# A change to a kernel

A Trainium2 kernel in Tile for eight cores. Each change is traced through the code before it is run; then its result is given, and at the end why.

## The inputs

From the reference program:

~~~python
kernel_name = 'mk_xattn_ffn_d2_seqx_r8_610894'
~~~

The reference program's inputs, by name, type and shape, before any split over the cores:

~~~text
x: bfloat16 [32, 128, 128]
ctx_1024: bfloat16 [32, 128, 128]
L0_xattn_Wq: bfloat16 [128, 128]
L0_xattn_bq: bfloat16 [128]
L0_xattn_Wk: bfloat16 [128, 128]
L0_xattn_bk: bfloat16 [128]
L0_xattn_Wv: bfloat16 [128, 128]
L0_xattn_bv: bfloat16 [128]
L0_xattn_Wo: bfloat16 [128, 128]
L0_xattn_bo: bfloat16 [128]
L0_ffn_gate_w: bfloat16 [8, 128]
L0_ffn_gate_b: bfloat16 [8]
L0_ffn_up_w: bfloat16 [8, 408, 128]
L0_ffn_up_b: bfloat16 [8, 408]
L0_ffn_gp_w: bfloat16 [8, 408, 128]
L0_ffn_gp_b: bfloat16 [8, 408]
L0_ffn_down_w: bfloat16 [8, 128, 408]
L0_ffn_down_b: bfloat16 [8, 128]
L1_xattn_Wq: bfloat16 [128, 128]
L1_xattn_bq: bfloat16 [128]
L1_xattn_Wk: bfloat16 [128, 128]
L1_xattn_bk: bfloat16 [128]
L1_xattn_Wv: bfloat16 [128, 128]
L1_xattn_bv: bfloat16 [128]
L1_xattn_Wo: bfloat16 [128, 128]
L1_xattn_bo: bfloat16 [128]
L1_ffn_wg: bfloat16 [8, 128]
L1_ffn_w1: bfloat16 [8, 256, 128]
L1_ffn_w3: bfloat16 [8, 256, 128]
L1_ffn_w2: bfloat16 [8, 128, 256]
~~~

## The kernel

This version passes the check below. Lines that stand in the diff are not repeated here, as marked.

~~~python
from contextlib import ExitStack
from concourse import mybir
from concourse.masks import make_identity
AF = mybir.ActivationFunctionType
OP = mybir.AluOpType
AX = mybir.AxisListType
ET = mybir.EngineType
BF = mybir.dt.bfloat16
FH = mybir.dt.float16
F32 = mybir.dt.float32
I32 = mybir.dt.int32
SH = ("core_a", "core_b", "hbm")
GROUPS = [list(range(8))]
EPS = 1e-5
QUAD_MAX = (10.9**2 * 128 / 144, 60.0**2 * 8 / 144)
SCALE = (1.0 / 128**0.5, 8.0**-0.5)
def input_shard_spec():
    s3 = (SH, None, None)
    return {
        "x": s3,
        "ctx_1024": s3,
        "L0_ffn_up_w": s3,
        "L0_ffn_gp_w": s3,
        "L0_ffn_down_w": s3,
        "L0_ffn_up_b": (SH, None),
        "L0_ffn_gp_b": (SH, None),
        "L1_ffn_w1": s3,
        "L1_ffn_w3": s3,
        "L1_ffn_w2": s3,
    }
def kernel(tc, ins, outs):
    nc = tc.nc
    out = outs[0] if hasattr(outs[0], "rearrange") else outs[0][:]
    ins = {k: v[:] if v.__class__.__name__ != "AP" else v for k, v in ins.items()}
    V, S, G, T = nc.vector, nc.scalar, nc.gpsimd, nc.tensor
    with ExitStack() as es:
        sb = es.enter_context(tc.sbuf_pool(name="sb", bufs=1))
        wk = es.enter_context(tc.sbuf_pool(name="wk", bufs=2))
        ps = es.enter_context(tc.psum_pool(name="ps", bufs=1))
        def big(shape=(128, 512), dtype=F32):
            return ps.tile(list(shape), dtype, tag="big", name="big", bufs=4)
        def yt(shape=(128, 512), dtype=F32):
            return ps.tile(list(shape), dtype, tag="y", name="y", bufs=2)
        def misc(shape=(128, 512), dtype=F32):
            return ps.tile(list(shape), dtype, tag="m", name="m", bufs=2)
        def scopy(o, i):
# ... lines 47 to 98 stand in the diff
            ld(nc.sync, brow[:, 4 + i, :], wname(1, "b" + n).unsqueeze(0))
# ... lines 100 to 135 stand in the diff
        GB = sb.tile([128, 8, 768], BF, name="GB")
        oall = sb.tile([128, 2, 8, 256], BF, name="oall")
        cc = es.enter_context(
            tc.collective(
                replica_groups=GROUPS, shared_outs=[GA[:], GB[:], oall[:, 0], oall[:, 1]], sems=4
            )
        )
        def allgather(k, dst, src):
            inc = cc.remote_dma_broadcast_einops(dst, src, remote_sem=cc.sems[k], repeat="R p f -> S p R f")
# ... lines 145 to 272 stand in the diff
                    op0=OP.subtract, op1=OP.mult,
                )
        def weigh(po, o):
            rd = wk.tile([128, 2, 16, 1], F32, name="rd")
            V.reciprocal(out=rd[:], in_=po[:, :, :, 8:9])
            V.tensor_tensor(
                out=o[:].rearrange("p b (h d) -> p (b h) d", d=8),
                in0=po[:, :, :, 0:8].rearrange("p b h d -> p (b h) d"),
# ... lines 281 to 342 stand in the diff
                po = yt((128, 2, 16, 9))
                for b in range(2):
                    kb = (2 * h + b) * 128
                    for s in range(4):
                        sc = big((128, 4, 128))
                        for j in range(4):
                            mm(
                                sc[:, j, :], qm[32 * s : 32 * s + 32, j, b, :],
                                KT[l][32 * s : 32 * s + 32, kb : kb + 128],
                            )
                        mx = wk.tile([128, 4, 1], F32, name="smx")
                        V.tensor_reduce(out=mx[:], in_=sc[:], axis=AX.X, op=OP.max)
                        d = wk.tile([128, 4, 128], F32, name="sd")
                        V.tensor_tensor(out=d[:], in0=sc[:], in1=mx[:].broadcast_to([128, 4, 128]), op=OP.subtract)
                        e = wk.tile([128, 4, 128], BF, name="se")
                        S.activation(out=e[:], in_=d[:], func=AF.Exp, scale=SCALE[l])
                        pt = misc((128, 1024), BF)
                        for j in range(4):
                            T.transpose(pt[:, j * 128 : j * 128 + 128], e[:, j, :], ident[:])
                        vcopy(PT[:, b, 4 * s : 4 * s + 4, :].rearrange("p h q -> p (h q)"), pt[:, 0:512])
# ... lines 363 to 398 stand in the diff
            for t in range(2):
                V.max(out=mx[:, t, :], in_=lg[:, t, :])
            mid = wk.tile([128, 2, 1], F32, name="mid")
            V.tensor_tensor(out=mid[:], in0=mx[:, :, 0:1], in1=mx[:, :, 1:2], op=OP.add)
            d = wk.tile([128, 2, 8], F32, name="gd")
# ... lines 404 to 422 stand in the diff
                for c, (hh, w) in enumerate(parts[e]):
                    for t in range(2):
                        mm(y[:, e, t, :], hh[:, t * 128 : t * 128 + 128], w, e == 0 and c == 0 and t == 0, c == n - 1)
            if last is None:
# ... lines 427 to 433 stand in the diff
                    G.tensor_tensor(out=acc[:], in0=acc[:], in1=yw[:, e], op=OP.add)
            else:
                for t in range(2):
# ... lines 437 to 564 stand in the diff
~~~

## The check

Each version is built for the chip and then run in the instruction-level simulator with its race detector on. The run must end, and the outputs must be finite and agree with the reference within bounds. A version can fail by a data race, a semaphore race, a deadlock, NaN or inf, wrong values, a read of memory that it has not written, or a refusal by the build. The simulator fills memory that was never written with NaN and refuses most reads of bytes that still belong to an earlier tile. Tile gives a tile its slot at its first write; tiles of one tag take their slots in the order in which the code first writes them, while other ready work may be reordered; a deadlock over slots is found when the kernel is built.

## Change 1, to the kernel above

~~~diff
--- before.py
+++ after.py
@@ -47,52 +47,60 @@
             S.activation(out=o, in_=i, func=AF.Identity)
         def vcopy(o, i):
             V.tensor_copy(out=o, in_=i)
+        id32 = sb.tile([128, 128], F32, name="id32")
+        make_identity(nc, id32[:])
+        nhalf = sb.tile([128, 2], F32, name="nhalf")
+        G.memset(nhalf[:], -0.5)
+        warm = sb.tile([128, 1], F32, name="warm")
+        V.memset(warm[:], 0.0)
+        one127 = sb.tile([1, 128], BF, name="one127")
+        V.memset(one127[:], 0.0)
+        V.memset(one127[:, 127:128], 1.0)
+        ones = sb.tile([1, 128], BF, name="ones")
+        V.memset(ones[:], 1.0)
+        lft = sb.tile([32, 2, 128], BF, name="lft")
+        V.memset(lft[:], 0.0)
+        erow = sb.tile([1, 2, 416], BF, name="erow")
+        V.memset(erow[:, :, 408:416], 0.0)
         ctx = sb.tile([128, 2, 256], BF, name="ctx")
         x_sb = sb.tile([128, 2, 256], BF, name="x_sb")
         wall = sb.tile([128, 8, 128], BF, name="wall")
         brow = sb.tile([1, 8, 128], BF, name="brow")
-        erow = sb.tile([1, 2, 416], BF, name="erow")
         grow = sb.tile([1, 8], BF, name="grow")
         gnat = sb.tile([8, 2, 128], BF, name="gnat")
         gpn = sb.tile([128, 3, 128], BF, name="gpn")
         upn = sb.tile([128, 3, 128], BF, name="upn")
-        lft = sb.tile([32, 2, 128], BF, name="lft")
         dn = sb.tile([128, 408], BF, name="dn")
         dbr = sb.tile([8, 128], BF, name="dbr")
         w1n = sb.tile([128, 2, 128], BF, name="w1n")
         w3n = sb.tile([128, 2, 128], BF, name="w3n")
         w2n = sb.tile([128, 256], BF, name="w2n")
-        V.memset(lft[:], 0.0)
-        V.memset(erow[:], 0.0)
         def ld(eng, dst, src):
             eng.dma_start(out=dst, in_=src)
         def wname(l, n):
             return ins[f"L{l}_xattn_{n}"]
         def half_view(ap):
             return ap.rearrange("b s d -> (b s d)").rearrange("(h p f) -> p h f", h=2, p=128)
-        id32 = sb.tile([128, 128], F32, name="id32")
-        make_identity(nc, id32[:])
-        nhalf = sb.tile([128, 2], F32, name="nhalf")
-        G.memset(nhalf[:], -0.5)
         ld(nc.scalar, x_sb[:], half_view(ins["x"]))
         ld(nc.sync, ctx[:], half_view(ins["ctx_1024"]))
         ld(nc.scalar, wall[:, 0, :], wname(0, "Wq"))
         ld(nc.sync, wall[:, 1, :], wname(0, "Wk"))
-        for i in range(2):
-            ld(nc.gpsimd, brow[:, i, :], wname(0, "b" + "qk"[i]).unsqueeze(0))
+        ld(nc.gpsimd, brow[:, 0, :], wname(0, "bq").unsqueeze(0))
+        ld(nc.gpsimd, brow[:, 1, :], wname(0, "bk").unsqueeze(0))
+        ld(nc.scalar, wall[:, 2, :], wname(0, "Wv"))
         ld(nc.sync, gpn[:], ins["L0_ffn_gp_w"][0, 0:384, :].rearrange("(c p) d -> p c d", p=128))
         ld(nc.scalar, upn[:], ins["L0_ffn_up_w"][0, 0:384, :].rearrange("(c p) d -> p c d", p=128))
-        ld(nc.gpsimd, erow[:, 0, 0:408], ins["L0_ffn_gp_b"])
-        ld(nc.gpsimd, erow[:, 1, 0:408], ins["L0_ffn_up_b"])
-        ld(nc.sync, wall[:, 2, :], wname(0, "Wv"))
-        ld(nc.gpsimd, brow[:, 2, :], wname(0, "bv").unsqueeze(0))
+        ld(nc.sync, dn[:], ins["L0_ffn_down_w"][0])
         ld(nc.sync, lft[0:24, 0, :], ins["L0_ffn_gp_w"][0, 384:408, :])
         ld(nc.sync, lft[0:24, 1, :], ins["L0_ffn_up_w"][0, 384:408, :])
-        ld(nc.sync, dn[:], ins["L0_ffn_down_w"][0])
+        ld(nc.gpsimd, brow[:, 2, :], wname(0, "bv").unsqueeze(0))
+        ld(nc.sync, erow[:, 0, 0:408], ins["L0_ffn_gp_b"])
+        ld(nc.sync, erow[:, 1, 0:408], ins["L0_ffn_up_b"])
         ld(nc.sync, wall[:, 3, :], wname(0, "Wo"))
-        ld(nc.gpsimd, brow[:, 3, :], wname(0, "bo").unsqueeze(0))
+        ld(nc.sync, brow[:, 3, :], wname(0, "bo").unsqueeze(0))
         ld(nc.sync, gnat[:, 0, :], ins["L0_ffn_gate_w"])
         ld(nc.sync, grow[:], ins["L0_ffn_gate_b"].unsqueeze(0))
+        ld(nc.sync, dbr[:], ins["L0_ffn_down_b"])
         for i, n in enumerate("qkvo"):
             ld(nc.sync, wall[:, 4 + i, :], wname(1, "W" + n))
         for i, n in enumerate("qkvo"):
@@ -100,36 +108,25 @@
         ld(nc.sync, w1n[:], ins["L1_ffn_w1"][0].rearrange("(c p) d -> p c d", p=128))
         ld(nc.sync, w3n[:], ins["L1_ffn_w3"][0].rearrange("(c p) d -> p c d", p=128))
         ld(nc.sync, w2n[:], ins["L1_ffn_w2"][0])
-        ld(nc.sync, dbr[:], ins["L0_ffn_down_b"])
         ld(nc.sync, gnat[:, 1, :], ins["L1_ffn_wg"])
-        warm = sb.tile([128, 1], F32, name="warm")
-        V.memset(warm[:], 0.0)
         S.activation(out=warm[:], in_=warm[:], func=AF.Exp)
-        ident = sb.tile([128, 128], BF, name="ident")
-        V.tensor_copy(out=ident[:], in_=id32[:])
-        idh = sb.tile([128, 128], FH, name="idh")
-        G.tensor_copy(out=idh[:], in_=id32[:])
-        nident = sb.tile([128, 128], BF, name="nident")
-        V.tensor_scalar(out=nident[:], in0=id32[:], scalar1=-1.0, scalar2=None, op0=OP.mult)
-        blk = sb.tile([128, 16], F32, name="blk")
-        V.tensor_reduce(out=blk[:], in_=id32[:].rearrange("p (h d) -> p h d", d=8), axis=AX.X, op=OP.add)
-        strip4 = sb.tile([128, 4], F32, name="strip4")
-        V.tensor_reduce(out=strip4[:], in_=id32[:].rearrange("p (s r) -> p s r", s=4), axis=AX.X, op=OP.add)
         cmask = sb.tile([128, 4, 128], FH, name="cmask")
         V.memset(cmask[:], 0.0)
         for j in range(4):
             V.memset(cmask[:, j, :].rearrange("p (s j d) -> p s j d", s=4, j=4)[:, :, j, :], 1.0)
-        one127 = sb.tile([1, 128], BF, name="one127")
-        V.memset(one127[:], 0.0)
-        V.memset(one127[:, 127:128], 1.0)
-        ones = sb.tile([1, 512], BF, name="ones")
-        V.memset(ones[:], 1.0)
+        ident = sb.tile([128, 128], BF, name="ident")
+        V.tensor_copy(out=ident[:], in_=id32[:])
+        nident = sb.tile([128, 128], BF, name="nident")
+        V.tensor_scalar(out=nident[:], in0=id32[:], scalar1=-1.0, scalar2=None, op0=OP.mult)
+        idh = sb.tile([128, 128], FH, name="idh")
+        V.tensor_copy(out=idh[:], in_=id32[:])
+        blk = sb.tile([128, 16], F32, name="blk")
+        strip4 = sb.tile([128, 4], F32, name="strip4")
         xnA = [[sb.tile([128, 2, 128], FH, name=f"xnA{l}{h}") for h in range(2)] for l in range(2)]
         xnF = [[sb.tile([128, 2, 128], F32, name=f"xnF{l}{h}") for h in range(2)] for l in range(2)]
         for h in range(2):
             G.memset(xnA[0][h][:, :, 127:128], 1.0)
-            G.memset(xnA[1][h][:, :, 127:128], 1.0)
-            G.memset(xnF[0][h][:, :, 127:128], 1.0)
+        VA = [sb.tile([128, 4, 16, 9], FH, name=f"VA{l}") for l in range(2)]
         WA = sb.tile([128, 1344], FH, name="WA")
         WB = sb.tile([128, 768], BF, name="WB")
         GA = sb.tile([128, 8, 1344], FH, name="GA")
@@ -145,128 +142,178 @@
             cc.wait_inc(cc.sems[k], inc, acquire=[dst])
         def mm(o, l, r, start=True, stop=True):
             T.matmul(o, lhsT=l, rhs=r, start=start, stop=stop, skip_group_check=True)
+        def run(gen):
+            for _ in gen:
+                pass
+        bg = []
+        def tick(n=1):
+            for _ in range(n):
+                while bg:
+                    try:
+                        next(bg[0])
+                        break
+                    except StopIteration:
+                        bg.pop(0)
+        def flush(gen):
+            while any(b is gen for b in bg):
+                tick()
         def tr_centred(o, w, k, start):
             mm(o, w, ident[0:k, 0:k], start, False)
             mm(o, w[:, 127:128].broadcast_to([k, 128]), nident[0:k, 0:k], False, False)
         ctxT = sb.tile([128, 512], BF, name="ctxT")
-        pc = misc((128, 1024), BF)
-        for h in range(2):
-            for i in range(2):
-                o = (2 * h + i) * 128
-                T.transpose(pc[:, o : o + 128], ctx[:, h, i * 128 : i * 128 + 128], ident[:])
-        for h in range(2):
-            (scopy if h else vcopy)(
-                ctxT[:, h * 256 : h * 256 + 256].rearrange("p (b i q) -> p i b q", b=2, i=2),
-                pc[:, h * 256 : h * 256 + 256].rearrange("p (i b q) -> p i b q", b=2, i=2),
-            )
-        wT, WqM, KT, VA, unsafe, wo32 = [], [], [], [], [], None
-        def prep_qk(l):
-            wt = sb.tile([128, 3, 128], BF, name=f"wT{l}")
-            p = big((128, 4, 128))
-            mm(p[:, 3, :], one127[:], brow[:, 4 * l, :], True, False)
-            for i in range(2):
-                mm(p[:, i, :], wall[:, 4 * l + i, :], ident[:], False, False)
+        def prep_ctx():
+            pc = misc((128, 1024), BF)
+            for h in range(2):
+                for i in range(2):
+                    o = (2 * h + i) * 128
+                    T.transpose(pc[:, o : o + 128], ctx[:, h, i * 128 : i * 128 + 128], ident[:])
+            for h in range(2):
+                (scopy if h else vcopy)(
+                    ctxT[:, h * 256 : h * 256 + 256].rearrange("p (b i q) -> p i b q", b=2, i=2),
+                    pc[:, h * 256 : h * 256 + 256].rearrange("p (i b q) -> p i b q", b=2, i=2),
+                )
+        wT = [sb.tile([128, 3, 128], BF, name=f"wT{l}") for l in range(2)]
+        WqM = [sb.tile([128, 4, 128], FH, name=f"WqM{l}") for l in range(2)]
+        KT = [sb.tile([128, 512], FH, name=f"KT{l}") for l in range(2)]
+        woT = [sb.tile([128, 128], (F32, FH)[l], name=f"woT{l}") for l in range(2)]
+        fl = [sb.tile([1, 1], I32, name=f"fl{l}") for l in range(2)]
+        gateT = sb.tile([128, 2, 8], F32, name="gateT")
+        def prep_qk(l, alloc):
+            p = alloc((128, 4, 128))
+            for i in (1, 0):
+                mm(p[:, i, :], wall[:, 4 * l + i, :], ident[:], i == 1, False)
             tr_centred(p[:, 3, :], wall[:, 4 * l, :], 128, False)
-            wqm = sb.tile([128, 4, 128], FH, name=f"WqM{l}")
-            scopy(wt[:, 0:2, :], p[:, 0:2, :])
+            mm(p[:, 3, :], one127[:], brow[:, 4 * l, :], False, False)
+            yield
+            scopy(wT[l][:, 0:2, :], p[:, 0:2, :])
             V.tensor_tensor(
-                out=wqm[:], in0=p[:, 3:4, :].broadcast_to([128, 4, 128]), in1=cmask[:], op=OP.mult
-            )
-            pk = big()
-            mm(pk[:], brow[:, 4 * l + 1, :], ones[:], True, False)
-            mm(pk[:], wt[:, 1, :], ctxT[:], False, True)
-            kt = sb.tile([128, 512], FH, name=f"KT{l}")
-            vcopy(kt[:], pk[:])
-            wT.append(wt), WqM.append(wqm), KT.append(kt)
-        def prep_v(l):
+                out=WqM[l][:], in0=p[:, 3:4, :].broadcast_to([128, 4, 128]), in1=cmask[:], op=OP.mult
+            )
+            yield
+            pk = alloc()
+            mm(pk[:], brow[:, 4 * l + 1, :], ones[:, 0:1].broadcast_to([1, 512]), True, False)
+            mm(pk[:], wT[l][:, 1, :], ctxT[:], False, True)
+            yield
+            scopy(KT[l][:], pk[:])
+        def prep_v(l, alloc):
             p = misc((128, 128))
             mm(p[:], wall[:, 4 * l + 2, :], ident[:])
-            scopy(wT[l][:, 2, :], p[:])
-            p = big((128, 4, 128))
-            mm(p[:], ones[:, 0:128], brow[:, 4 * l + 2 : 4 * l + 3, :].broadcast_to([1, 4, 128]), True, False)
+            yield
+            vcopy(wT[l][:, 2, :], p[:])
+            V.memset(VA[l][:, :, :, 8:9], 1.0)
+            yield
+            p = alloc((128, 4, 128))
+            mm(p[:], ones[:], brow[:, 4 * l + 2 : 4 * l + 3, :].broadcast_to([1, 4, 128]), True, False)
             for b in range(4):
                 mm(p[:, b, :], ctxT[:, b * 128 : (b + 1) * 128], wT[l][:, 2, :], False, True)
-            va = sb.tile([128, 4, 16, 9], FH, name=f"VA{l}")
-            V.memset(va[:], 1.0)
-            vcopy(va[:, :, :, 0:8], p[:].rearrange("p b (h d) -> p b h d", d=8))
-            VA.append(va)
+            yield
+            vcopy(VA[l][:, :, :, 0:8], p[:].rearrange("p b (h d) -> p b h d", d=8))
         def prep_o(l):
             p = misc((128, 128))
             mm(p[:], wall[:, 4 * l + 3, :], ident[:])
-            t = sb.tile([128, 128], (F32, FH)[l], name=f"woT{l}")
-            vcopy(t[:], p[:])
-            return t
+            yield
+            vcopy(woT[l][:], p[:])
         def guard(l):
             k32 = wk.tile([128, 512], F32, name="k32")
             G.tensor_copy(out=k32[:], in_=KT[l][:])
             b16 = wk.tile([1, 128], BF, name="b16")
             V.tensor_scalar(out=b16[:], in0=brow[:, 4 * l, :], scalar1=1.0 / 16, scalar2=None, op0=OP.mult)
+            if l == 0:
+                V.tensor_reduce(out=blk[:], in_=id32[:].rearrange("p (h d) -> p h d", d=8), axis=AX.X, op=OP.add)
+            yield
             p = misc((128, 128))
             mm(p[:], brow[:, 4 * l, :], b16[:], True, False)
             mm(p[:], wT[l][:, 0, :], wT[l][:, 0, :], False, True)
+            yield
             g = wk.tile([128, 16, 8], F32, name="gq")
             V.tensor_tensor(
                 out=g[:], in0=p[:].rearrange("p (h d) -> p h d", d=8),
                 in1=blk[:].unsqueeze(2).broadcast_to([128, 16, 8]), op=OP.mult,
             )
-            u = yt()
+            yield
+            u = misc()
             mm(u[:], g[:].rearrange("p h d -> p (h d)"), k32[:])
+            yield
             prod = wk.tile([128, 512], F32, name="prod")
             V.tensor_tensor(out=prod[:], in0=u[:], in1=k32[:], op=OP.mult)
-            r = yt()
+            yield
+            r = misc()
             mm(r[0:16, :], blk[:], prod[:])
+            yield
             qm = wk.tile([16, 1], F32, name="qm")
             V.tensor_reduce(out=qm[:], in_=r[0:16, :], axis=AX.X, op=OP.max)
+            yield
             p = misc((128, 128))
             mm(p[0:1, 0:16], qm[:], id32[0:16, 0:16])
+            yield
             q1 = wk.tile([1, 1], F32, name="q1")
             V.tensor_reduce(out=q1[:], in_=p[0:1, 0:16], axis=AX.X, op=OP.max)
-            fl = sb.tile([1, 1], I32, name=f"fl{l}")
-            V.tensor_scalar(out=fl[:], in0=q1[:], scalar1=QUAD_MAX[l], scalar2=None, op0=OP.is_le)
-            unsafe.append(fl)
+            V.tensor_scalar(out=fl[l][:], in0=q1[:], scalar1=QUAD_MAX[l], scalar2=None, op0=OP.is_le)
         def prep_experts0():
-            for k, nat in ((0, gpn), (1, upn)):
-                p = big()
-                mm(p[:, 0:416], one127[:], erow[:, k, :], True, False)
-                for c in range(3):
-                    tr_centred(p[:, c * 128 : (c + 1) * 128], nat[:, c, :], 128, False)
-                tr_centred(p[:, 384:416], lft[:, k, :], 32, False)
-                (scopy if k else vcopy)(WA[:, 416 * k : 416 * k + 416], p[:, 0:416])
             dl = sb.tile([128, 4, 32], BF, name="dl")
             V.memset(dl[:], 0.0)
+            for k, nat in ((0, gpn), (1, upn)):
+                p = misc()
+                for c in range(3):
+                    tr_centred(p[:, c * 128 : (c + 1) * 128], nat[:, c, :], 128, c == 0)
+                    if c == 1:
+                        yield
+                tr_centred(p[:, 384:416], lft[:, k, :], 32, False)
+                mm(p[:, 0:416], one127[:], erow[:, k, :], False, False)
+                yield
+                vcopy(WA[:, 416 * k : 416 * k + 416], p[:, 0:416])
             vcopy(dl[:, :, 0:24], dn[:, 384:408].unsqueeze(1).broadcast_to([128, 4, 24]))
-            p = big()
+            p = misc()
             for c in range(3):
                 mm(p[:, c * 128 : (c + 1) * 128], dn[:, c * 128 : (c + 1) * 128], ident[:])
             mm(p[:, 384:512], dl[:].rearrange("p a b -> p (a b)"), ident[:])
-            scopy(WA[:, 832:1344], p[:])
+            yield
+            vcopy(WA[:, 832:1344], p[:])
             allgather(0, GA[:], WA[:])
         def prep_experts1():
-            p = big()
+            p = misc()
             for i, w in enumerate((w1n[:, 0, :], w1n[:, 1, :], w3n[:, 0, :], w3n[:, 1, :])):
                 mm(p[:, i * 128 : (i + 1) * 128], w, ident[:])
+            yield
             vcopy(WB[:, 0:512], p[:])
-            p = big()
+            yield
+            p = misc()
             for i in range(2):
                 mm(p[:, i * 128 : (i + 1) * 128], w2n[:, i * 128 : (i + 1) * 128], ident[:])
+            yield
             vcopy(WB[:, 512:768], p[:, 0:256])
             allgather(1, GB[:], WB[:])
-        gateT = sb.tile([128, 2, 8], F32, name="gateT")
         def prep_gates():
             p = misc((128, 16))
-            mm(p[:, 0:8], one127[:], grow[:], True, False)
-            tr_centred(p[:, 0:8], gnat[:, 0, :], 8, False)
+            tr_centred(p[:, 0:8], gnat[:, 0, :], 8, True)
+            mm(p[:, 0:8], one127[:], grow[:], False, False)
             mm(p[:, 8:16], gnat[:, 1, :], ident[0:8, 0:8], False, True)
+            yield
             vcopy(gateT[:].rearrange("p a b -> p (a b)"), p[:])
+            for h in range(2):
+                G.memset(xnA[1][h][:, :, 127:128], 1.0)
+                G.memset(xnF[0][h][:, :, 127:128], 1.0)
+        GL = sb.tile([128, 2, 8, 32], FH, name="GL")
+        DLM = sb.tile([128, 8, 128], FH, name="DLM")
+        def leftovers():
+            V.tensor_reduce(out=strip4[:], in_=id32[:].rearrange("p (s r) -> p s r", s=4), axis=AX.X, op=OP.add)
+            for k in range(2):
+                G.tensor_copy(out=GL[:, k, :, :], in_=GA[:, :, 384 + 416 * k : 416 + 416 * k])
+            for e in range(8):
+                G.tensor_scalar(
+                    out=DLM[:, e, :], in0=GA[:, e, 1216:1344], scalar1=strip4[:, e % 4 : e % 4 + 1], scalar2=1.0,
+                    op0=OP.mult, op1=OP.mult,
+                )
         def layernorm(xin, xn, cols):
-            mv = wk.tile([128, 2, 2], F32, name="ln_mv")
+            mv = wk.tile([128, 2, 2], F32, name="ln_mv", bufs=3)
             for t in range(2):
                 st = wk.tile([128, 6], F32, name="ln_st", bufs=4)
                 V.bn_stats(out=st[:], in_=xin[:, t, :])
                 V.bn_aggr(out=mv[:, t, :], in_=st[:])
-            rstd = wk.tile([128, 2], F32, name="ln_rstd")
+            rstd = wk.tile([128, 2], F32, name="ln_rstd", bufs=3)
             G.tensor_scalar(out=rstd[:], in0=mv[:, :, 1], scalar1=EPS, scalar2=0.0, op0=OP.add, op1=OP.add)
             G.tensor_tensor(out=rstd[:], in0=rstd[:], in1=nhalf[:], op=OP.pow)
+            yield
             for t in range(2):
                 V.tensor_scalar(
                     out=xn[:, t, 0:cols], in0=xin[:, t, 0:cols], scalar1=mv[:, t, 0:1], scalar2=rstd[:, t : t + 1],
@@ -281,62 +328,38 @@
                 in1=rd[:].rearrange("p b h o -> p (b h) o").broadcast_to([128, 32, 8]),
                 op=OP.mult,
             )
-        def queries(l, h, xin):
+        QM = [[sb.tile([128, 4, 2, 128], FH, name=f"QM{l}{h}") for h in range(2)] for l in range(2)]
+        def queries(l, h, xin, alloc):
             xn = xnA[l][h]
-            layernorm(xin, xn, 127)
+            yield from layernorm(xin, xn, 127)
+            yield
             p = misc((128, 1024), FH)
             for t in range(2):
                 T.transpose(p[:, t * 128 : t * 128 + 128], xn[:, t, :], idh[:])
+            yield
             xT = wk.tile([128, 2, 128], FH, name="xT")
             vcopy(
                 xT[:].rearrange("p b (i q) -> p i b q", i=2),
                 p[:, 0:256].rearrange("p (i b q) -> p i b q", i=2, b=2),
             )
             xT = xT[:].rearrange("p b q -> p (b q)")
-            qm = sb.tile([128, 4, 2, 128], FH, name=f"QM{l}{h}")
+            yield
             for jj in range(2):
-                p = big((128, 2, 256))
+                p = alloc((128, 2, 256))
                 for j in range(2):
                     mm(p[:, j, :], WqM[l][:, 2 * jj + j, :], xT)
+                yield
                 (vcopy if jj else scopy)(
-                    qm[:, 2 * jj : 2 * jj + 2, :, :].rearrange("p j b q -> p j (b q)"), p[:]
+                    QM[l][h][:, 2 * jj : 2 * jj + 2, :, :].rearrange("p j b q -> p j (b q)"), p[:]
                 )
-            return qm
-        def attend(l, h, b, qm, po):
-            PT = wk.tile([128, 16, 128], (FH, BF)[l], name=f"PT{l}")
-            kb = (2 * h + b) * 128
-            for s in range(4):
-                sc = big()
-                mm(sc[:], KT[l][32 * s : 32 * s + 32, kb : kb + 128], qm[32 * s : 32 * s + 32, :, b, :])
-                S.activation(
-                    out=PT[:, 4 * s : 4 * s + 4, :].rearrange("p h q -> p (h q)"), in_=sc[:], func=AF.Exp,
-                    scale=SCALE[l],
+        flags = {}
+        def flag(l):
+            if l not in flags:
+                flags[l] = nc.values_load(
+                    fl[l][:], engines=[ET.PE, ET.DVE, ET.Activation], min_val=0, max_val=1,
+                    skip_runtime_bounds_check_because="is_le writes 0 or 1",
                 )
-                for hd in range(4 * s, 4 * s + 4):
-                    mm(po[:, b, hd, :], PT[:, hd, :], VA[l][:, 2 * h + b, hd, :])
-        def attention(l, xin, fill):
-            res = []
-            for h in range(2):
-                if h == 0:
-                    qm = queries(l, 0, xin[0])
-                    po = yt((128, 2, 16, 9))
-                    fill[0]()
-                    attend(l, 0, 0, qm, po)
-                    fill[1]()
-                    attend(l, 0, 1, qm, po)
-                    qm2 = queries(l, 1, xin[1])
-                    po2 = yt((128, 2, 16, 9))
-                    attend(l, 1, 0, qm2, po2)
-                    fill[2]()
-                else:
-                    attend(l, 1, 1, qm2, po2)
-                    yield res[0]
-                    qm, po = qm2, po2
-                o = sb.tile([128, 2, 128], (F32, FH)[l], name=f"o{l}{h}")
-                weigh(po, o)
-                attention_slow(l, h, qm, o)
-                res.append(project(l, h, o, xin[h], wo[l]))
-            yield res[1]
+            return flags[l]
         def attention_slow(l, h, qm, o):
             with tc.If(flag(l) < 1):
                 PT = wk.tile([128, 2, 16, 128], BF, name="PS")
@@ -363,36 +386,76 @@
                     for hd in range(16):
                         mm(po[:, b, hd, :], PT[:, b, hd, :], VA[l][:, 2 * h + b, hd, :])
                 weigh(po, o)
-        def project(l, h, o, xin, wo):
+        def attention(l, hooks):
+            o = [sb.tile([128, 2, 128], (F32, FH)[l], name=f"o{l}{h}") for h in range(2)]
+            po, pts, todo = [None, None], {}, []
+            tiles = [(h, b, s) for h in range(2) for b in range(2) for s in range(4)]
+            def values(h, b, s):
+                for j, hd in enumerate(range(4 * s, 4 * s + 4)):
+                    mm(po[h][:, b, hd, :], pts[h, b][:, hd, :], VA[l][:, 2 * h + b, hd, :])
+                if (b, s) == (1, 3):
+                    weigh(po[h], o[h])
+            for i, (h, b, s) in enumerate(tiles):
+                if (b, s) == (0, 0):
+                    po[h] = yt((128, 2, 16, 9))
+                if s == 0:
+                    pts[h, b] = wk.tile([128, 16, 128], (FH, BF)[l], name=f"PT{l}")
+                kb = (2 * h + b) * 128
+                sc = big()
+                mm(sc[:], KT[l][32 * s : 32 * s + 32, kb : kb + 128], QM[l][h][32 * s : 32 * s + 32, :, b, :])
+                S.activation(
+                    out=pts[h, b][:, 4 * s : 4 * s + 4, :].rearrange("p h q -> p (h q)"), in_=sc[:], func=AF.Exp,
+                    scale=SCALE[l],
+                )
+                if i:
+                    values(*tiles[i - 1])
+                if i == 9:
+                    attention_slow(l, 0, QM[l][0], o[0])
+                if i in hooks:
+                    hooks[i](o)
+                tick(2)
+            values(*tiles[-1])
+            attention_slow(l, 1, QM[l][1], o[1])
+            return o
+        xa = {}
+        x16 = [[sb.tile([128, 256], FH, name=f"x16{l}{h}") for h in range(2)] for l in range(2)]
+        comb = [[sb.tile([128, 2, 8], F32, name=f"comb{l}{h}") for h in range(2)] for l in range(2)]
+        acc0 = [sb.tile([128, 2, 128], F32, name=f"acc0{h}") for h in range(2)]
+        def chain(l, h, o, xin):
             dt = (F32, FH)[l]
             p = misc((128, 512) if l == 0 else (128, 1024), dt)
             for b in range(2):
                 T.transpose(p[:, b * 128 : b * 128 + 128], o[:, b, :], (id32, idh)[l][:])
+            yield
             oT = wk.tile([128, 2, 128], dt, name=f"oT{l}")
             vcopy(
                 oT[:].rearrange("p i (b q) -> p b i q", b=2),
                 p[:, 0:256].rearrange("p (b i q) -> p b i q", i=2, b=2),
             )
+            yield
             p = misc((128, 2, 128))
-            mm(p[:], ones[:, 0:128], brow[:, 4 * l + 3 : 4 * l + 4, :].broadcast_to([1, 2, 128]), True, False)
+            mm(p[:], ones[:], brow[:, 4 * l + 3 : 4 * l + 4, :].broadcast_to([1, 2, 128]), True, False)
             for t in range(2):
-                mm(p[:, t, :], oT[:, t, :], wo[:], False, True)
+                mm(p[:, t, :], oT[:, t, :], woT[l][:], False, True)
+            yield
             xo = sb.tile([128, 2, 128], F32, name=f"xa{l}{h}")
             V.tensor_tensor(out=xo[:], in0=p[:], in1=xin, op=OP.add)
-            return xo
-        def gate_input(l, h, xin):
+            xa[l, h] = xo
             xn = xnF[l][h]
-            layernorm(xin, xn, 127 if l == 0 else 128)
+            yield from layernorm(xo, xn, 127 if l == 0 else 128)
+            yield
             p = misc()
             for t in range(2):
                 T.transpose(p[:, t * 128 : t * 128 + 128], xn[:, t, :], id32[:])
+            yield
             x32 = wk.tile([128, 256], F32, name="x32")
-            x16 = sb.tile([128, 256], FH, name=f"x16{l}{h}")
+            scopy(x16[l][h][:], p[:, 0:256])
             vcopy(x32[:], p[:, 0:256])
-            scopy(x16[:], p[:, 0:256])
+            yield
             p = misc((128, 2, 8))
             for t in range(2):
                 mm(p[:, t, :], x32[:, t * 128 : t * 128 + 128], gateT[:, l, :])
+            yield
             lg = wk.tile([128, 2, 8], F32, name="lg")
             vcopy(lg[:], p[:])
             mx = wk.tile([128, 2, 8], F32, name="mx")
@@ -404,19 +467,35 @@
             V.scalar_tensor_tensor(
                 out=d[:], in0=mid[:].broadcast_to([128, 2, 8]), scalar=-0.5, in1=lg[:], op0=OP.mult, op1=OP.add
             )
-            S.activation(out=d[:], in_=d[:], func=AF.Tanh)
             m = wk.tile([128, 2, 8], F32, name="gm")
             V.tensor_tensor(out=m[:], in0=lg[:], in1=mx[:, :, 1:2].broadcast_to([128, 2, 8]), op=OP.is_ge)
+            yield
+            S.activation(out=d[:], in_=d[:], func=AF.Tanh)
+            yield
             V.tensor_scalar(out=d[:], in0=d[:], scalar1=0.5, scalar2=0.5, op0=OP.mult, op1=OP.add)
             V.tensor_tensor(out=m[:], in0=m[:], in1=d[:], op=OP.mult)
             r = wk.tile([128, 2, 1], F32, name="gr")
             V.tensor_reduce(out=r[:], in_=m[:], axis=AX.X, op=OP.add)
             V.tensor_scalar(out=r[:], in0=r[:], scalar1=1e-20 if l == 0 else 0.0, scalar2=None, op0=OP.add)
             V.reciprocal(out=r[:], in_=r[:])
-            comb = sb.tile([128, 2, 8], F32, name=f"comb{l}{h}")
-            V.tensor_tensor(out=comb[:], in0=m[:], in1=r[:].broadcast_to([128, 2, 8]), op=OP.mult)
-            return x16, comb
-        def down(parts, comb, g, acc, last):
+            V.tensor_tensor(out=comb[l][h][:], in0=m[:], in1=r[:].broadcast_to([128, 2, 8]), op=OP.mult)
+            if l == 0:
+                cb = wk.tile([128, 2, 8], FH, name="cb")
+                vcopy(cb[:], comb[l][h][:])
+                yield
+                p = misc((128, 1024), FH)
+                for t in range(2):
+                    T.transpose(p[0:8, t * 128 : t * 128 + 128], cb[:, t, :], idh[:])
+                yield
+                cT = wk.tile([8, 256], FH, name="cT")
+                vcopy(cT[:], p[0:8, 0:256])
+                yield
+                p = misc((128, 2, 128))
+                for t in range(2):
+                    mm(p[:, t, :], cT[:, t * 128 : t * 128 + 128], dbr[:])
+                yield
+                V.tensor_tensor(out=acc0[h][:], in0=p[:], in1=xo[:], op=OP.add)
+        def down(parts, cmb, g, acc, last):
             y = yt((128, 2, 2, 128))
             for e in range(2):
                 n = len(parts[e])
@@ -427,7 +506,7 @@
                 yw = wk.tile([128, 2, 2, 128], F32, name="yw")
                 V.tensor_tensor(
                     out=yw[:], in0=y[:],
-                    in1=comb[:, :, 2 * g : 2 * g + 2].rearrange("p t e -> p e t").unsqueeze(3).broadcast_to([128, 2, 2, 128]),
+                    in1=cmb[:, :, 2 * g : 2 * g + 2].rearrange("p t e -> p e t").unsqueeze(3).broadcast_to([128, 2, 2, 128]),
                     op=OP.mult,
                 )
                 for e in range(2):
@@ -437,128 +516,138 @@
                     for e in range(2):
                         V.scalar_tensor_tensor(
                             out=last[:, t, :] if e else acc[:, t, :], in0=y[:, e, t, :],
-                            scalar=comb[:, t, 2 * g + e : 2 * g + e + 1], in1=acc[:, t, :],
+                            scalar=cmb[:, t, 2 * g + e : 2 * g + e + 1], in1=acc[:, t, :],
                             op0=OP.mult, op1=OP.add,
                         )
-        def ffn0(h, xin, x16, comb):
-            cb = wk.tile([128, 2, 8], FH, name="cb")
-            vcopy(cb[:], comb[:])
-            p = misc((128, 1024), FH)
-            for t in range(2):
-                T.transpose(p[0:8, t * 128 : t * 128 + 128], cb[:, t, :], idh[:])
-            cT = wk.tile([8, 256], FH, name="cT")
-            vcopy(cT[:], p[0:8, 0:256])
-            p = misc((128, 2, 128))
-            for t in range(2):
-                mm(p[:, t, :], cT[:, t * 128 : t * 128 + 128], dbr[:])
-            acc = sb.tile([128, 2, 128], F32, name=f"acc0{h}")
-            V.tensor_tensor(out=acc[:], in0=p[:], in1=xin[:], op=OP.add)
-            count = [0]
-            def pair(ws):
+        def ffn0(done):
+            hs, silus, downs = {}, [], []
+            n = 0
+            def pair(h, key, ws):
+                nonlocal n
                 u, g = big((128, 2, 256)), big((128, 2, 256))
                 for c in range(2):
-                    mm(u[:, c, :], ws[c][1], x16[:])
+                    mm(u[:, c, :], ws[c][1], x16[0][h][:])
                 for c in range(2):
-                    mm(g[:, c, :], ws[c][0], x16[:])
+                    mm(g[:, c, :], ws[c][0], x16[0][h][:])
                 us = wk.tile([128, 2, 256], F32, name="us", bufs=3)
-                count[0] += 1
-                (vcopy if count[0] % 5 == 0 else scopy)(us[:], u[:])
+                n += 1
+                (vcopy if n % 5 == 0 else scopy)(us[:], u[:])
                 z = wk.tile([128, 2, 256], F32, name="z", bufs=3)
                 V.tensor_tensor(out=z[:], in0=g[:], in1=us[:], op=OP.mult)
-                hh = wk.tile([128, 2, 256], FH, name="h", bufs=9)
+                hh = wk.tile([128, 2, 256], FH, name="h", bufs=10)
+                hs[h, key] = hh
+                silus.append((hh, z))
+                if len(silus) > 1:
+                    drain()
+            def drain():
+                hh, z = silus.pop(0)
                 S.activation(out=hh[:], in_=z[:], func=AF.Silu)
-                return [hh[:, 0, :], hh[:, 1, :]]
-            hl = None
-            for g in range(4):
-                ws = [
-                    (GA[:, 2 * g + e, c * 128 : (c + 1) * 128], GA[:, 2 * g + e, 416 + c * 128 : 544 + c * 128])
-                    for e in range(2)
-                    for c in range(3)
-                ]
-                hs = pair(ws[0:2]) + pair(ws[2:4]) + pair(ws[4:6])
-                if hl is None:
-                    hl = pair(
-                        [[GL[:, k, 4 * j : 4 * j + 4, :].rearrange("p e f -> p (e f)") for k in range(2)] for j in range(2)]
-                    )
-                parts = [
-                    [(hs[3 * e + c], GA[:, 2 * g + e, 832 + c * 128 : 960 + c * 128]) for c in range(3)]
-                    + [(hl[g // 2], DLM[:, 2 * g + e, :])]
-                    for e in range(2)
-                ]
+            def group_down(h, g):
+                parts = []
+                for e in range(2):
+                    part = []
+                    for c in range(3):
+                        q = 3 * e + c
+                        part.append((hs[h, (g, q // 2)][:, q % 2, :], GA[:, 2 * g + e, 832 + c * 128 : 960 + c * 128]))
+                    part.append((hs[h, "l"][:, g // 2, :], DLM[:, 2 * g + e, :]))
+                    parts.append(part)
                 x2 = sb.tile([128, 2, 128], F32, name=f"x2{h}") if g == 3 else None
-                down(parts, comb, g, acc, x2)
-            return x2
-        def ffn1(h, xin, x16, comb):
-            acc = xin
-            ob = sb.tile([128, 2, 128], BF, name=f"ob{h}")
-            for g in range(4):
-                parts = []
-                for e in (2 * g, 2 * g + 1):
-                    a, b = big((128, 2, 256)), big((128, 2, 256))
-                    for c in range(2):
-                        mm(a[:, c, :], GB[:, e, c * 128 : (c + 1) * 128], x16[:])
-                    for c in range(2):
-                        mm(b[:, c, :], GB[:, e, 256 + c * 128 : 384 + c * 128], x16[:])
-                    us = wk.tile([128, 2, 256], FH, name="us1", bufs=3)
-                    S.activation(out=us[:], in_=a[:], func=AF.Silu)
-                    hh = wk.tile([128, 2, 256], FH, name="h", bufs=9)
-                    V.tensor_tensor(out=hh[:], in0=b[:], in1=us[:], op=OP.mult)
-                    parts.append(
-                        [(hh[:, c, :], GB[:, e, 512 + c * 128 : 640 + c * 128]) for c in range(2)]
-                    )
-                down(parts, comb, g, acc, ob if g == 3 else None)
+                down(parts, comb[0][h], g, acc0[h], x2)
+                if x2 is not None:
+                    done(h, x2)
+            lw = [
+                [GL[:, k, 4 * j : 4 * j + 4, :].rearrange("p e f -> p (e f)") for k in range(2)] for j in range(2)
+            ]
+            for h in range(2):
+                if h:
+                    flush(bg[0] if bg else None)
+                for g in range(4):
+                    ws = [
+                        (GA[:, 2 * g + e, c * 128 : (c + 1) * 128], GA[:, 2 * g + e, 416 + c * 128 : 544 + c * 128])
+                        for e in range(2)
+                        for c in range(3)
+                    ]
+                    items = [((g, i), ws[2 * i : 2 * i + 2]) for i in range(3)]
+                    if g == 0:
+                        items.append(("l", lw))
+                    for k, (key, w) in enumerate(items):
+                        pair(h, key, w)
+                        if k == 1 and downs:
+                            group_down(*downs.pop(0))
+                        tick()
+                    downs.append((h, g))
+            drain()
+            group_down(*downs.pop(0))
+        def ffn1(done):
+            downs = []
+            for h in range(2):
+                if h:
+                    flush(bg[0] if bg else None)
+                ob = sb.tile([128, 2, 128], BF, name=f"ob{h}")
+                for g in range(4):
+                    parts = []
+                    for e in (2 * g, 2 * g + 1):
+                        a, b = big((128, 2, 256)), big((128, 2, 256))
+                        for c in range(2):
+                            mm(a[:, c, :], GB[:, e, c * 128 : (c + 1) * 128], x16[1][h][:])
+                        for c in range(2):
+                            mm(b[:, c, :], GB[:, e, 256 + c * 128 : 384 + c * 128], x16[1][h][:])
+                        us = wk.tile([128, 2, 256], FH, name="us1", bufs=3)
+                        S.activation(out=us[:], in_=a[:], func=AF.Silu)
+                        hh = wk.tile([128, 2, 256], FH, name="h", bufs=10)
+                        V.tensor_tensor(out=hh[:], in0=b[:], in1=us[:], op=OP.mult)
+                        parts.append(
+                            [(hh[:, c, :], GB[:, e, 512 + c * 128 : 640 + c * 128]) for c in range(2)]
+                        )
+                        if downs and e % 2 == 1:
+                            downs.pop(0)()
+                        tick(2)
+                    def work(h=h, g=g, parts=parts, ob=ob):
+                        down(parts, comb[1][h], g, xa[1, h], ob if g == 3 else None)
+                        if g == 3:
+                            done(h, ob)
+                    downs.append(work)
+            downs.pop(0)()
+        def store(h, ob):
             allgather(2 + h, oall[:, h], ob[:].rearrange("p t d -> p (t d)"))
             nc.sync.dma_start(
                 out=out.rearrange("b s d -> (b s d)").rearrange("(r h p f) -> h p r f", h=2, r=8, p=128)[h],
                 in_=oall[:, h],
             )
         xv = [x_sb[:, h, :].rearrange("p (t d) -> p t d", t=2) for h in range(2)]
-        flags = {}
-        def flag(l):
-            if l not in flags:
-                flags[l] = nc.values_load(
-                    unsafe[l][:], engines=[ET.PE, ET.DVE, ET.Activation], min_val=0, max_val=1,
-                    skip_runtime_bounds_check_because="is_le writes 0 or 1",
-                )
-            return flags[l]
-        wo, GL, DLM = [], None, None
-        def fill_a():
-            prep_experts0()
-            prep_v(0)
-        def fill_b():
-            guard(0)
-        def fill_c():
-            wo.append(prep_o(0))
-            prep_gates()
-        def leftovers():
-            GL = sb.tile([128, 2, 8, 32], FH, name="GL")
-            for k in range(2):
-                G.tensor_copy(out=GL[:, k, :, :], in_=GA[:, :, 384 + 416 * k : 416 + 416 * k])
-            DLM = sb.tile([128, 8, 128], FH, name="DLM")
-            for e in range(8):
-                G.tensor_scalar(
-                    out=DLM[:, e, :], in0=GA[:, e, 1216:1344], scalar1=strip4[:, e % 4 : e % 4 + 1], scalar2=1.0,
-                    op0=OP.mult, op1=OP.mult,
-                )
-            return GL, DLM
-        def none():
-            pass
-        prep_qk(0)
-        att = attention(0, xv, (fill_a, fill_b, fill_c))
-        x1 = next(att)
-        gi = gate_input(0, 0, x1)
-        GL, DLM = leftovers()
-        x1b = next(att)
-        prep_qk(1)
-        prep_v(1)
-        wo.append(prep_o(1))
-        guard(1)
-        prep_experts1()
-        x2 = [ffn0(0, x1, *gi)]
-        x2.append(ffn0(1, x1b, *gate_input(0, 1, x1b)))
-        att = attention(1, [x2[0][:], x2[1][:]], (none, none, none))
-        x3 = next(att)
-        gi = gate_input(1, 0, x3)
-        x3b = next(att)
-        ffn1(0, x3, *gi)
-        ffn1(1, x3b, *gate_input(1, 1, x3b))
+        with tc.manual_schedule():
+            q0 = queries(0, 0, xv[0], big)
+            next(q0)
+            q1 = queries(0, 1, xv[1], misc)
+            next(q1)
+            prep_ctx()
+            run(prep_qk(0, big))
+            run(q0)
+            run(prep_v(0, big))
+            bg += [prep_experts0(), q1, guard(0), prep_o(0), prep_gates()]
+            def after_first(l, xin):
+                def hook(o):
+                    bg.append(chain(l, 0, o[0], xin[0]))
+                return hook
+            def before_second(gen):
+                return lambda o: flush(gen)
+            o = attention(0, {7: before_second(q1), 9: lambda o: (flush(bg[-1] if bg else None), after_first(0, xv)(o))})
+            if bg:
+                flush(bg[-1])
+            leftovers()
+            bg += [chain(0, 1, o[1], xv[1])]
+            first = bg[0]
+            bg += [prep_qk(1, misc), prep_v(1, misc), prep_o(1), guard(1), prep_experts1()]
+            x2 = {}
+            qs = {}
+            def x2_done(h, t):
+                x2[h] = t[:]
+                qs[h] = queries(1, h, t[:], misc)
+                bg.append(qs[h])
+            ffn0(x2_done)
+            flush(qs[0])
+            o = attention(1, {7: before_second(qs[1]), 9: after_first(1, x2)})
+            if bg:
+                flush(bg[-1])
+            bg.append(chain(1, 1, o[1], x2[1]))
+            ffn1(store)
~~~

### Trace

1. The hunks, in order.
 - Setup: constants move earlier. `ones` shrinks to [1,128], `erow` is zeroed only in columns 408:416, and loads change queue. `blk` and `strip4` are declared here but filled later.
 - Preparation: `prep_*` and `guard` become generators. A list `bg` is advanced by `tick` and `flush`. `wT`, `WqM`, `KT`, `woT`, `VA`, `fl` and `gateT` are declared up front.
 - Query path: `layernorm` and `queries` become generators, `QM` is declared up front, and `flag` reads `fl[l]`.
 - Attention: one loop of 16 tiles, with `values` one trip behind, `attention_slow` at `i == 9`, then hooks, then `tick(2)`.
 - Chain and FFN: projection, gating and the bias part of FFN 0 merge into `chain`. `ffn0` and `ffn1` tick as they go, and tag "h" has 10 buffers.
 - Driver: everything runs under `tc.manual_schedule()`.

2. Are the reordered accumulation starts sound? In `prep_qk` the first matmul into the bank is `i == 1` with start True. The Trainium skill's PSUM page states that this clears the bits of the whole 2 KiB bank over the quadrants written. Slots 0 and 3 then see clear bits: the first write overwrites, and the later `nident` and `one127` matmuls add. `prep_experts0` starts at `c == 0` and ends with `one127` over 0:416, which is fully written by 3·128 + 32 columns. `prep_gates` starts on 0:8, and 8:16 then overwrites. All three close on the start flags.

3. Are the narrowed memsets still covering? `erow` columns 0:408 come from the two loads and 408:416 from `V.memset(erow[:, :, 408:416], 0.0)`, so all 416 are written. `lft` is zeroed in full and rows 0:24 are then loaded. `ones[:, 0:1].broadcast_to([1, 512])` reads one written element. In `VA`, column 8 comes from the memset and 0:8 from the final copy. These are complete.

4. `blk` is now written in `guard(0)` before its first yield, and is read two segments later in the same generator. `strip4` is written at the head of `leftovers`, ahead of the `DLM` reads. Column 127 of `xnA[1]` and `xnF[0]` is written at the end of `prep_gates`, which the flush in hook 9 finishes before `chain(0, 0)` is appended. These orders hold.

5. `fl[0]` is declared without a write. Its writer is the last segment of `guard(0)`: `V.tensor_scalar(out=fl[l][:], ...)`, after the eighth yield. Its reader is `nc.values_load(fl[l][:], ...)`, called from `with tc.If(flag(l) < 1)` in `attention_slow`. Does the writer get emitted before the reader? The segments have to be counted.

6. The list on entry to attention 0 is `[prep_experts0(), q1, guard(0), prep_o(0), prep_gates()]`. One tick is one `next` that reaches a yield; an exhausted generator is popped and the next one advanced in that same tick.
 - `prep_experts0`: each of two `k` trips yields at `c == 1` and again before its copy, giving 4; one more comes before `vcopy(WA[:, 832:1344], p[:])`. Total 5.
 - `q1`: the driver's `next(q1)` already consumed the yield inside `layernorm`. Left are the yield after `yield from`, one after the transposes, one after `xT`, and one for each `jj`. Total 5.
 - `guard(0)`: after `b16`/`blk`, after `p`, `g`, `u`, `prod`, `r`, `qm` and the second `p`. Total 8.

7. The loop by hand.
 - Trip 0 uses ticks 1 and 2; trip 2 ends at tick 6, in which `prep_experts0` finishes and `q1` gives its first remaining yield.
 - Tick 10, at the end of trip 4, is the fifth yield of `q1`. Tick 11 in trip 5 pops `q1` and reaches guard's first yield.
 - Trip 7 runs hook `before_second(q1)`. `q1` is no longer in `bg`, so `any(b is gen for b in bg)` is false and nothing advances. Ticks 15 and 16 are guard's fifth and sixth yields.
 - Trip 8 uses ticks 17 and 18: guard's seventh and eighth yields. Guard now stands just after `mm(p[0:1, 0:16], qm[:], id32[0:16, 0:16])`; `q1` and `fl[0]` are unwritten.
 - Trip 9 runs `values(*tiles[8])`, then `if i == 9: attention_slow(l, 0, ...)`.

8. Could a flush come in before that read? Hook 9 contains `flush(bg[-1] if bg else None)`, which would finish guard, but `if i in hooks` stands below the `attention_slow` line. The driver's calls to `run` do not touch `bg`, and nothing ticks before trip 0. The write of `fl[0]` is emitted one segment after the load.

9. Can scheduling rescue it? A dependency tracker sees a load followed by a write, so it orders the write after the load. No earlier instruction writes `fl[0]`, and `bufs=1` under its own name gives it no previous content. The three engines' registers would be loaded from unwritten bytes.

10. A second concern is in the same place. Guard's last `p`, of tag "m" with 2 buffers, is still unread when the slow path writes eight `pt` tiles of that tag. If slots rotate strictly, a later `pt` would wait for a reader emitted after it. Whether the slots rotate is not settled by the printed lines; this is possible, not certain, and stands after the flag load.

11. For layer 1, `guard(1)` is ahead of `qs[0]` in `bg`, and `flush(qs[0])` drains everything before it, so `fl[1]` is written in time.

12. Weighing: the load of `fl[0]` before its only write follows from a fixed count, 18 yields against 18 ticks, on every schedule. The slot wait of step 10 comes later and is uncertain. The expected first failure is a read of memory never written, the flag tile in `attention_slow(0, 0)`.

Verdict before the run: it reads memory that it has not written, or goes out of bounds (chance of passing: 5 in 100).

### Result

The version deadlocked.

~~~text
concourse.bass_interp.DeadlockException: Deadlock detected!
Tile m_459 (needed by I-445, BassTileConditionalBlock from kernel.py::364) is waiting for a slot of tag 'm' (without tag= or offset=, a tile's tag is its name) of pool 'ps' (bufs=2); only 1 of that tag's slots is held (by m_431), but this control-flow block can't start until as many are free as its body uses.
If the tiles on a line above must be live at the same time, raise bufs= for their tag or give some of them another tag.
Core 0, ins I-620, InstTensorReduce from kernel.py::250 deadlocked waiting for instruction I-445, BassTileConditionalBlock from kernel.py::364 to start in instruction I-620
Core 0, ins I-621, InstTensorScalarPtr from kernel.py::251 deadlocked waiting for instruction I-620, InstTensorReduce from kernel.py::250 to complete in instruction I-621
Core 0, ins I-623, InstMatmult from kernel.py::144 deadlocked waiting for instruction I-595, InstMatmult from kernel.py::384 to start in instruction I-623
Core 0, ins I-623, InstMatmult from kernel.py::144 deadlocked waiting for instruction I-445, BassTileConditionalBlock from kernel.py::364 to start in instruction I-623
Core 0, ins I-624, InstTensorCopy from kernel.py::49 deadlocked waiting for instruction I-623, InstMatmult from kernel.py::144 to complete in instruction I-624
Core 0, ins I-624, InstTensorCopy from kernel.py::49 deadlocked waiting for instruction I-595, InstMatmult from kernel.py::384 to start in instruction I-624
Core 0, ins I-624, InstTensorCopy from kernel.py::49 deadlocked waiting for instruction I-621, InstTensorScalarPtr from kernel.py::251 to start in instruction I-624
Core 0, ins I-626, InstMatmult from kernel.py::144 deadlocked waiting for instruction I-623, InstMatmult from kernel.py::144 to start in instruction I-626
Core 0, ins I-627, InstMatmult from kernel.py::144 deadlocked waiting for instruction I-626, InstMatmult from kernel.py::144 to start in instruction I-627
[cut]
~~~

## Trying a fix

Step 10 found it: `m_431` is the last `p` of `guard(0)`, its reader `I-620` stands behind block `I-445`, which wants both "m" slots for `m_459`. By step 7, 18 ticks leave it suspended. The repair must finish `bg` before either block; the top of `attention_slow` serves both calls.

~~~diff
--- before.py
+++ after.py
@@ -362,4 +362,5 @@
             return flags[l]
         def attention_slow(l, h, qm, o):
+            flush(bg[-1] if bg else None)
             with tc.If(flag(l) < 1):
                 PT = wk.tile([128, 2, 16, 128], BF, name="PS")
~~~

The flush emits guard's reduction and the write of `fl[0]` before the flag load. It also mends the second call: `chain(0, 0)` has 14 yields against 14 ticks in trips 9 to 15, so its last `p` was unread there. Hook 9 then finds `bg` empty. Tag "y" has one slot free beside `po[1]`, which the body needs. Races or space faults behind the deadlock remain possible, but the printed counts favour passing. Chance of passing: 77 in 100.

The patched version passed the check.

The run shows that the patched version gets past the build and the simulator; it was not run on a chip. It tested both calls together, so neither is proven alone. The flush cures the fault. The cause's "must finish `bg`" is too wide: only the suspended generator held an "m" slot that the block wanted. `prep_o(0)` and `prep_gates()` need not precede the first block, and their place behind it is given up.

## Why change 1 failed

The deciding rule is in the message: a control-flow block starts only when as many slots of a tag are free as its body uses. The body calls `pt = misc((128, 1024), BF)` eight times, so it wants both slots of the tag at once. Before the change, `fill_b` ran `guard(0)` to its end ahead of the first block, and the straight-line code suspended no generator there.

On a chip. The build stops while the instructions are being ordered, so no program exists and nothing reaches a chip.

The trace in hindsight. Step 10 held the reported pair: guard's last `p` and the slow path's `pt`. It treated the case as a question of rotation ("If slots rotate strictly") and left it "possible, not certain". It did not treat the `tc.If` body as one unit that must have its slots before it starts.

Step 12 then ranked the early load of `fl[0]` first, although a slot deadlock is found while building, before any simulated read. The counts of steps 6 and 7 are right and were enough to show the tile held at the block.

The early flag load of steps 5 to 9 stands in the printed order, but no run shows what it would give. The patched version does not have it: its flush finishes guard before `flag(l)` is called. No step counted the yields of `chain(0, 0)` against the second call.

To carry over. When generators are interleaved by ticks around a `tc.If`, count the yields up to the block and list every tile of the body's tags that is first written before the block and whose last reader is emitted after it. As many slots as the body uses for the tiles that it first writes must be free before the block starts, and that failure precedes any simulated read.
